# Ordering of the residual-bias add after the plane split in the GpSimd loop of the second graph layer, for groups whose transposes go by DMA

A Trainium2 kernel in raw Bass, reviewed for correctness before it was run.

## The reference

~~~python
import numpy as np
import jax
import jax.numpy as jnp
def _softmax(x, axis=-1):
    return jax.nn.softmax(x, axis=axis)
def _gelu(x):
    return jax.nn.gelu(x, approximate=True)
def _silu(x):
    return jax.nn.silu(x)
def _sigmoid(x):
    return jax.nn.sigmoid(x)
def _layernorm(x, axis=-1, eps=1e-5):
    m = jnp.mean(x, axis=axis, keepdims=True)
    v = jnp.var(x, axis=axis, keepdims=True)
    return (x - m) / jnp.sqrt(v + eps)
def _scatter_add(tgt, idx, src, axis=0):
    return tgt.at[idx].add(src)
def _segment_sum(src, seg, n):
    return jax.ops.segment_sum(src, seg, n)
kernel_name = 'mk_adj_resnorm_d2_adj_768_4b7732'
def setup_inputs(seed: int = 0):
    np.random.seed(seed)
    _w = jnp.asarray
    def _rec_inputs():
        import jax
        import jax.numpy as jnp
        _gk = jax.random.key(seed)
        x = -0.0005963 + 1.001 * jax.random.normal(jax.random.fold_in(_gk, 1), (128, 64, 768), jnp.float32)
        _a = jax.random.bernoulli(jax.random.fold_in(_gk, 2), 0.125, (128, 64, 64))
        _a = jnp.logical_or(_a, jnp.swapaxes(_a, -1, -2))
        _a = jnp.logical_or(_a, jnp.eye(64, dtype=bool))
        adj = _a
        return x, adj
    x, adj = _rec_inputs()
    def _L0_gnn_setup():
        import jax, jax.numpy as jnp
        import numpy as np
        ATT_HEAD = 12
        IN_DIM = 768
        OUT_DIM = IN_DIM // ATT_HEAD
        LEAKY_ALPHA = 0.2
        B, N = (8, 512)
        key = jax.random.key(seed)
        ks = jax.random.split(key, 8)
        feat_in = jax.random.normal(ks[0], (B, N, IN_DIM), dtype=jnp.float32)
        adj = jax.random.randint(ks[1], (B, N, N), 0, 2) > 0
        lim_W = float(np.sqrt(6.0 / (IN_DIM + OUT_DIM)))
        W = jax.random.uniform(ks[2], (ATT_HEAD, IN_DIM, OUT_DIM), minval=-lim_W, maxval=lim_W, dtype=jnp.float32)
        b = jnp.zeros((OUT_DIM,), dtype=jnp.float32)
        lim_w = float(np.sqrt(6.0 / (OUT_DIM + 1)))
        w_src = jax.random.uniform(ks[3], (ATT_HEAD, OUT_DIM, 1), minval=-lim_w, maxval=lim_w, dtype=jnp.float32)
        w_dst = jax.random.uniform(ks[4], (ATT_HEAD, OUT_DIM, 1), minval=-lim_w, maxval=lim_w, dtype=jnp.float32)
        std_H = float(np.sqrt(2.0 / (IN_DIM + IN_DIM)))
        H_w = jax.random.normal(ks[5], (IN_DIM, IN_DIM), dtype=jnp.float32) * std_H
        H_b = jax.random.normal(ks[6], (IN_DIM,), dtype=jnp.float32) * 0.01
        return {'feat_in': feat_in, 'adj': adj, 'W': W, 'b': b, 'w_src': w_src, 'w_dst': w_dst, 'H_w': H_w, 'H_b': H_b}
    _L0_gnn_all = _L0_gnn_setup()
    _L0_gnn_in = {k: v for k, v in _L0_gnn_all.items() if k in ('W', 'b', 'w_src', 'w_dst', 'H_w', 'H_b', )}
    del _L0_gnn_all
    def _L1_gnn_setup():
        import jax, jax.numpy as jnp
        import numpy as np
        B, S, H = (4, 2048, 768)
        NUM_HEADS = 6
        HEAD_SIZE = H // NUM_HEADS
        NEG = -9000000000000000.0
        def _heads(x):
            b, s, _ = x.shape
            return x.reshape(b, s, NUM_HEADS, HEAD_SIZE).transpose(0, 2, 1, 3)
        key = jax.random.key(seed)
        ks = jax.random.split(key, 10)
        seq_inputs = jax.random.normal(ks[0], (B, S, H), dtype=jnp.float32)
        gm = jax.random.randint(ks[1], (B, S, S), 0, 2) > 0
        graph_mask = gm | jnp.eye(S, dtype=bool)[None]
        sc = 1.0 / np.sqrt(H)
        Wq = jax.random.normal(ks[2], (H, H), dtype=jnp.float32) * sc
        bq = jnp.zeros((H,), dtype=jnp.float32)
        Wk = jax.random.normal(ks[3], (H, H), dtype=jnp.float32) * sc
        bk = jnp.zeros((H,), dtype=jnp.float32)
        Wv = jax.random.normal(ks[4], (H, H), dtype=jnp.float32) * sc
        bv = jnp.zeros((H,), dtype=jnp.float32)
        Wf = jax.random.normal(ks[5], (H, H), dtype=jnp.float32) * sc
        bf = jnp.zeros((H,), dtype=jnp.float32)
        return {'seq_inputs': seq_inputs, 'Wq': Wq, 'bq': bq, 'Wk': Wk, 'bk': bk, 'Wv': Wv, 'bv': bv, 'Wf': Wf, 'bf': bf, 'graph_mask': graph_mask}
    _L1_gnn_all = _L1_gnn_setup()
    _L1_gnn_in = {k: v for k, v in _L1_gnn_all.items() if k in ('Wq', 'bq', 'Wk', 'bk', 'Wv', 'bv', 'Wf', 'bf', )}
    del _L1_gnn_all
    return {
        "x": x,
        "adj": adj,
        "L0_gnn_W": _L0_gnn_in["W"],
        "L0_gnn_b": _L0_gnn_in["b"],
        "L0_gnn_w_src": _L0_gnn_in["w_src"],
        "L0_gnn_w_dst": _L0_gnn_in["w_dst"],
        "L0_gnn_H_w": _L0_gnn_in["H_w"],
        "L0_gnn_H_b": _L0_gnn_in["H_b"],
        "L1_gnn_Wq": _L1_gnn_in["Wq"],
        "L1_gnn_bq": _L1_gnn_in["bq"],
        "L1_gnn_Wk": _L1_gnn_in["Wk"],
        "L1_gnn_bk": _L1_gnn_in["bk"],
        "L1_gnn_Wv": _L1_gnn_in["Wv"],
        "L1_gnn_bv": _L1_gnn_in["bv"],
        "L1_gnn_Wf": _L1_gnn_in["Wf"],
        "L1_gnn_bf": _L1_gnn_in["bf"],
    }
def reference(x, adj, L0_gnn_W, L0_gnn_b, L0_gnn_w_src, L0_gnn_w_dst, L0_gnn_H_w, L0_gnn_H_b, L1_gnn_Wq, L1_gnn_bq, L1_gnn_Wk, L1_gnn_bk, L1_gnn_Wv, L1_gnn_bv, L1_gnn_Wf, L1_gnn_bf):
    import jax
    import jax.numpy as jnp
    def _L0_gnn_ref(feat_in, adj, W, b, w_src, w_dst, H_w, H_b):
        import jax, jax.numpy as jnp
        import numpy as np
        ATT_HEAD = 12
        IN_DIM = 768
        OUT_DIM = IN_DIM // ATT_HEAD
        LEAKY_ALPHA = 0.2
        B, N = (8, 512)
        h = jnp.einsum('bnd,ade->bane', feat_in, W)
        th = jnp.tanh(h)
        attn_src = jnp.einsum('bane,aeo->bano', th, w_src)
        attn_dst = jnp.einsum('bane,aeo->bano', th, w_dst)
        attn = attn_src + jnp.swapaxes(attn_dst, 2, 3)
        attn = jnp.where(attn >= 0, attn, LEAKY_ALPHA * attn)
        mask = ~adj[:, None, :, :]
        attn = jnp.where(mask, jnp.float32(-999.0), attn)
        attn = jax.nn.softmax(attn, axis=-1)
        feat_out = jnp.einsum('banm,bame->bane', attn, h) + b
        feat_out = jnp.swapaxes(feat_out, 1, 2).reshape(feat_in.shape[0], feat_in.shape[1], -1)
        feat_out = jax.nn.elu(feat_out)
        gate = jax.nn.sigmoid(feat_in @ H_w.T + H_b)
        return gate * feat_out + (1.0 - gate) * feat_in
    def _L1_gnn_ref(seq_inputs, Wq, bq, Wk, bk, Wv, bv, Wf, bf, graph_mask):
        import jax, jax.numpy as jnp
        import numpy as np
        B, S, H = (4, 2048, 768)
        NUM_HEADS = 6
        HEAD_SIZE = H // NUM_HEADS
        NEG = -9000000000000000.0
        def _heads(x):
            b, s, _ = x.shape
            return x.reshape(b, s, NUM_HEADS, HEAD_SIZE).transpose(0, 2, 1, 3)
        q = _heads(seq_inputs @ Wq + bq)
        k = _heads(seq_inputs @ Wk + bk)
        v = _heads(seq_inputs @ Wv + bv)
        scores = jnp.einsum('bhqd,bhkd->bhqk', q, k) / np.sqrt(HEAD_SIZE)
        bias = jnp.where(graph_mask, 0.0, NEG)[:, None]
        probs = jax.nn.softmax(scores + bias, axis=-1)
        ctx = jnp.einsum('bhqk,bhkd->bhqd', probs, v)
        ctx = ctx.transpose(0, 2, 1, 3).reshape(seq_inputs.shape[0], seq_inputs.shape[1], H)
        return ctx @ Wf + bf
    x = _layernorm(x + _L0_gnn_ref(x, adj, L0_gnn_W, L0_gnn_b, L0_gnn_w_src, L0_gnn_w_dst, L0_gnn_H_w, L0_gnn_H_b), axis=-1)
    x = _layernorm(x + _L1_gnn_ref(x, L1_gnn_Wq, L1_gnn_bq, L1_gnn_Wk, L1_gnn_bk, L1_gnn_Wv, L1_gnn_bv, L1_gnn_Wf, L1_gnn_bf, adj), axis=-1)
    return x
_drawn_inputs = setup_inputs
def setup_inputs(seed=0):
    import zlib
    import numpy as np
    out = dict(_drawn_inputs(seed))
    spreads = {'L0_gnn_b': (0.0, 0.1),
     'L1_gnn_bq': (0.0, 0.286),
     'L1_gnn_bk': (0.0, 2.0),
     'L1_gnn_bv': (0.0, 0.1),
     'L1_gnn_bf': (0.0, 0.1)}
    factors = {'L0_gnn_H_b': 33.86}
    for name, (base, spread) in spreads.items():
        noise = np.random.default_rng([zlib.crc32(name.encode()), seed]).standard_normal(out[name].shape)
        drawn = base * np.exp(spread * noise) if base else spread * noise
        out[name] = jnp.asarray(drawn.astype(out[name].dtype))
    for name, factor in factors.items():
        out[name] = (out[name] * factor).astype(out[name].dtype)
    return out
~~~

## The kernel before

This version failed with a data race:

~~~text
RaceCondition: Single-core race (core 0)
WRITE(x_even_74) without proper synchronization with prior op READ(x_even_74) which is Pool instruction #152, but this WRITE is only synchronized with Pool instructions through #151.
Prior Instruction I-2500 :  PL TensorCopy wait:S[x1_ready]>=5 out=[dt.uint16@planes1_119_set:[[3072, 128], [1, 1536]]] in=[dt.uint16@x_even_74_set:[[3072, 128], [1, 2], [2, 768]]]  update:S[split1_done]++1
Current Instruction I-2503 :  PL TensorTensor out=[dt.float32@x_even_74_set:[[1536, 128], [1, 768]]] in=[dt.float32@x_even_74_set:[[1536, 128], [1, 768]], dt.float32@bf_all_124_set:[[768, 128], [1, 768]]] op=AluOpType.add  update:S[biased]++1
~~~

Parts that the change does not touch are left out, as marked.

~~~python
from contextlib import ExitStack
import concourse.bass as bass
from concourse import mybir
F32 = mybir.dt.float32
F32R = mybir.dt.float32r
U8 = mybir.dt.uint8
U16 = mybir.dt.uint16
I32 = mybir.dt.int32
ALU = mybir.AluOpType
ACT = mybir.ActivationFunctionType
AX_X = mybir.AxisListType.X
P = 128
NODES = 64
D = 768
KC = D // P
HALF = D // 2
HEADS0, E0 = 12, 64
HEADS1, E1 = 6, 128
SCALE1 = float(1.0 / (E1 ** 0.5))
LEAKY = 0.2
MASKED0 = -999.0
MASKED1 = -9000000000000000.0
EPS = 1e-5
RSQRT_SEED = float(0x5F3759DF)
GT = 2
GN = GT * P
# ... lines 27 to 42 left out
RSQRT_STEPS = 13
# ... lines 44 to 52 left out
def two_graph_layers(nc, x, adj, W0, b0, w_src, w_dst, H_t, H_b, Wq, bq, Wk, bk, Wv, bv, Wf, bf, out):
    NT = x.shape[0] // P
    NG = x.shape[0] // GN
    HB = HEADS0 // 2
    EW = E0 + 1
    BLK = 512
    PAIRS = HEADS1 // 2
    PN = 2 * GT
    EARLY = 6
    BY_DMA = 2
    PREFETCH = 14
    feat_rows = nc.dram_tensor("feat_scratch", list(x.shape), F32).ap()
    gate_rows = nc.dram_tensor("gate_scratch", list(x.shape), F32).ap()
    dst_rows = nc.dram_tensor("dst_scratch", [2, P * HEADS0], F32).ap()
# ... lines 67 to 72 left out
    with ExitStack() as ctx:
        def sem(name):
            return ctx.enter_context(nc.semaphore(name))
# ... lines 76 to 78 left out
        MAT = KC * D * 4
# ... lines 80 to 90 left out
        BOTH = 8 * MAT
# ... lines 92 to 97 left out
        S = BOTH + 800 + GT * D * 4
# ... lines 99 to 149 left out
        with ExitStack() as banks0:
            ps_hg = banks0.enter_context(nc.psum_tensor("ps_hg", [P, 3 * BLK], F32))
            ps_t = banks0.enter_context(nc.psum_tensor("ps_t", [P, 2, BLK], F32))
            ps_pv = banks0.enter_context(nc.psum_tensor("ps_pv", [P, 2, BLK], F32))
        ps_k, ps_s, ps_pt, ps_c, ps_a0, ps_a1, ps_a2, ps_q = (
            ctx.enter_context(nc.psum_tensor(name, [P, BLK], F32))
# ... lines 156 to 188 left out
        x1T_done, x1hi_done, x1lo_done = (sem(n) for n in ("x1T_done", "x1hi_done", "x1lo_done"))
        split1_done, turned1, joined1 = (sem(n) for n in ("split1_done", "turned1", "joined1"))
        v_done, v_copied, o_done, o_added = (sem(n) for n in ("v_done", "v_copied", "o_done", "o_added"))
        q_done, q_copied, k_done, k_copied, s_done = (
# ... lines 193 to 202 left out
        def copy_block(copy, buf, t, g, signal):
# ... lines 204 to 206 left out
            copy(out_, src_).then_inc(signal, 1)
        def turn_of(G, t):
            return GT * (G - BY_DMA) + t + 1
        w0_chunks = [(src_, c, raw[:, c, cols], w0_hi[:, c, cols], w0_lo[:, c, cols])
                     for src_, raw, cols in ((W0, w0_raw, slice(0, D)), (H_t, w0_raw, slice(D, 2 * D))) for c in range(KC)]
# ... lines 212 to 216 left out
        def load_chunk(sp, chunk, signal):
            src_, c, raw, _, _ = chunk
            sp.dma_start(raw, src_[c * P:(c + 1) * P, :]).then_inc(signal, 16)
        def w0_round(act, n):
            _, _, raw, hi, _ = w0_chunks[n]
            act.wait_ge(w0_in[n], 16)
            act.copy(hi, raw).then_inc(w0_rounded, 1)
        def w0_rest(dve, n):
            _, _, raw, hi, lo = w0_chunks[n]
            dve.wait_ge(w0_rounded, n + 1)
            dve.tensor_tensor(lo, raw, hi.bitcast(F32), ALU.subtract).then_inc(w0_ready, 1)
        def w1_round(act, n):
            _, _, raw, hi, _ = w1_chunks[n]
            act.wait_ge(w1_in[n], 16)
            act.copy(hi, raw).then_inc(w1_rounded, 1)
        def w1_rest(dve, n):
            _, _, raw, hi, lo = w1_chunks[n]
            dve.wait_ge(w1_rounded, n + 1)
            dve.tensor_tensor(lo, raw, hi.bitcast(F32), ALU.subtract).then_inc(w1_ready, 1)
        @block.sync
        def _(sp):
            def load_x(T):
                sp.dma_start(x_tok[:, :], x_t[T]).then_inc(x_in, 16)
            def load_adj(T):
                sp.dma_start(adj_u8[:, T % 4, :], adj_t[T]).then_inc(adj_in[T % 4], 16)
            def store_gate(T):
                sp.wait_ge(gate_done, 2 * (T + 1))
                sp.dma_start(gate_t[T], gate[:, :]).then_inc(gate_stored, 16)
            def store_feat(T):
                sp.wait_ge(elu_done, T + 1)
                rows = feat_t[T].rearrange("(g n) (half f) -> half n g f", g=2, half=2)
                for half in range(2):
                    sp.dma_start(rows[half], feat[graph(half), :].rearrange("n (g f) -> n g f", g=2)).then_inc(feat_stored, 16)
            def spread_dst(T):
                sp.wait_ge(dst_done, T + 1)
                if T >= 1:
                    sp.wait_ge(sum_done, T)
                sp.dma_start(dst_rows[T % 2].rearrange("(p a) -> p a", p=P), dst[:, :]).then_inc(dst_stored, 16)
                sp.wait_ge(dst_stored, 16 * (T + 1))
                for g in range(2):
                    sp.dma_start(dst_all[graph(g), :],
                                 dst_rows[T % 2][g * D:(g + 1) * D].partition_broadcast(NODES)).then_inc(dst_in, 16)
            def turn_x(T):
                sp.wait_ge(split_done, T - 1)
                if T >= 3:
                    sp.wait_ge(joined, T - 2)
                sp.dma_start_transpose(planesT.rearrange("p h (c n) -> p (h c) n", n=P),
                                       planes.rearrange("p h (c d) -> p (h c) d", d=P)).then_inc(turned, 16)
            load_x(0)
            sp.dma_start(b_less1[:, :], b0.partition_broadcast(P)).then_inc(b_in, 16)
            for n in range(KC):
                load_chunk(sp, w0_chunks[n], w0_in[n])
            sp.wait_ge(xT_done, 1)
            load_x(1)
            for n in range(KC, 2 * KC):
                load_chunk(sp, w0_chunks[n], w0_in[n])
            for T in range(2):
                load_adj(T)
            for out_, row, signal in ((wdst_all, w_dst, wdst_in), (Hb_less1, H_b, Hb_in), (wsrc_all, w_src, wsrc_in)):
                sp.dma_start(out_[:, :], row.partition_broadcast(P)).then_inc(signal, 16)
            sp.wait_ge(xT_done, 2)
            load_x(2)
            for T in range(NT):
                if T >= 1:
                    store_gate(T - 1)
                if T + 2 < NT:
                    turn_x(T + 2)
                    if T + 3 < NT:
                        load_x(T + 3)
                    sp.wait_ge(mask_done, T + 1)
                    load_adj(T + 2)
                spread_dst(T)
                if T >= 2:
                    store_feat(T - 2)
                if T == EARLY - 1:
                    sp.dma_start(x1_tok[0][:, :, :], x_g[0]).then_inc(x1_in[0], 16)
                    for t in range(GT):
                        sp.wait_ge(feat_stored, 32 * (t + 1))
                        sp.wait_ge(gate_stored, 16 * (t + 1))
                        sp.dma_start(feat_first[:, t, :], feat_t[t]).then_inc(fg_first[t], 16)
                        sp.dma_start(gate_first[:, t, :], gate_t[t]).then_inc(fg_first[t], 16)
                if T == NT - 1:
                    sp.wait_ge(joined, NT - 2)
                    for n in range(EARLY_W1 - 2, EARLY_W1):
                        load_chunk(sp, w1_chunks[n], w1_in[n])
                if PREFETCH <= T < PREFETCH + EARLY_W1 - 2:
                    n = T - PREFETCH
                    if n == 0:
                        sp.wait_ge(gated_done, GT)
                        sp.wait_ge(mixed, GT)
                    load_chunk(sp, w1_chunks[n], w1_in[n])
            sp.wait_ge(split_done, NT - 2)
            sp.dma_start(adj1_u8[:, 0], adj_g[0]).then_inc(adj1_in[0], 16)
            sp.dma_start(adj1_u8[:, 1], adj_g[1]).then_inc(adj1_in[1], 16)
            for col, bias in ((bq_col, bq), (bk_col, bk), (bv_col, bv)):
                sp.dma_start(col[:, :], bias).then_inc(cols_in, 16)
            sp.wait_ge(g_done, NT)
            for n in range(EARLY_W1, 4 * KC):
                load_chunk(sp, w1_chunks[n], w1_in[n])
            store_gate(NT - 1)
            store_feat(NT - 2)
            def feat_and_gate(G, t):
                sp.wait_ge(feat_stored, 32 * (GT * G + t + 1))
                sp.wait_ge(gate_stored, 16 * (GT * G + t + 1))
                sp.dma_start(feat_in[:, :], feat_t[GT * G + t]).then_inc(fg_in, 16)
                sp.dma_start(gate_in[:, :], gate_t[GT * G + t]).then_inc(fg_in, 16)
            sp.wait_ge(src_done, NT)
            sp.wait_ge(z_done, NT)
            feat_and_gate(1, 0)
            sp.wait_ge(pt_done, NT)
            sp.dma_start(x1_tok[1][:, :, :], x_g[1]).then_inc(x1_in[1], 16)
            store_feat(NT - 1)
            sp.wait_ge(gate_stored, 16 * NT)
            sp.dma_start(bf_all[:, :], bf.partition_broadcast(P)).then_inc(bf_in, 16)
            sp.wait_ge(mixed, GT + 1)
            feat_and_gate(1, 1)
            def turn_x1(G, t):
                sp.wait_ge(split1_done, turn_of(G, t))
                sp.wait_ge(v_done, 2 * GT * G)
                sp.dma_start_transpose(planes1T[:, t].rearrange("p h (c n) -> p (h c) n", n=P),
                                       planes1[:, t].rearrange("p h (c d) -> p (h c) d", d=P)).then_inc(turned1, 16)
            for G in range(NG):
                s = G % 2
                if BY_DMA <= G + 1 < NG:
                    for t in range(GT):
                        turn_x1(G + 1, t)
                if G + 2 < NG:
                    sp.wait_ge(mixed, GT * (G + 2))
                    if G + 1 >= BY_DMA:
                        sp.wait_ge(turned1, 16 * turn_of(G + 1, GT - 1))
                    feat_and_gate(G + 2, 0)
                for t in range(GT):
                    sp.wait_ge(norm_done, GT * G + t + 1)
                    sp.dma_start(out_g[G][:, t, :], x1_tok[s][:, t, :]).then_inc(stored[s], 16)
                if G + 2 < NG:
                    sp.dma_start(adj1_u8[:, s], adj_g[G + 2]).then_inc(adj1_in[s], 16)
                    sp.wait_ge(stored[s], 16 * GT * (G // 2 + 1))
                    sp.dma_start(x1_tok[s][:, :, :], x_g[G + 2]).then_inc(x1_in[s], 16)
                    sp.wait_ge(mixed, GT * (G + 2) + 1)
                    feat_and_gate(G + 2, 1)
            for s in range(2):
                sp.wait_ge(stored[s], 16 * GT * (NG // 2))
        @block.gpsimd
        def _(pool):
            pool.memset(ones[:, :], 1.0).then_inc(memsets, 1)
            identity(pool, ident[:, :], ones[:, :], memsets, ident_ok)
            def split_x(T):
                pool.wait_ge(x_in, 16 * (T + 1))
                if T >= 3:
                    pool.wait_ge(turned, 16 * (T - 2))
                pool.tensor_copy(planes[:, :, :],
                                 x_tok[:, :].bitcast(U16).rearrange("p (d h) -> p h d", h=2)).then_inc(split_done, 1)
            pool.wait_ge(b_in, 16)
            pool.tensor_scalar(b_less1[:, :], b_less1[:, :], -1.0, None, ALU.add).then_inc(memsets, 1)
            def gated(G, t, feat_, gate_):
                pool.wait_ge(x1_in[G % 2], 16 * (G // 2 + 1))
                if G == 0:
                    pool.wait_ge(fg_first[t], 32)
                else:
                    pool.wait_ge(fg_in, 32 * (GT * (G - 1) + t + 1))
                pool.tensor_tensor(feat_, feat_, x1_tok[G % 2][:, t, :], ALU.subtract).then_inc(delta_done, 1)
                pool.wait_ge(delta_done, GT * G + t + 1)
                pool.tensor_tensor(feat_, feat_, gate_, ALU.mult).then_inc(gated_done, 1)
            for T in range(NT):
                if T + 2 < NT:
                    split_x(T + 2)
                if T == 0:
                    pool.wait_ge(wsrc_in, 16)
                pool.wait_ge(thdst_done, T + 1)
                pool.wait_ge(ident_ok, 1)
                if T >= 1:
                    pool.wait_ge(src_done, T)
                pool.tensor_tensor(th_src[:, :], th[:, :], wsrc_all[:, :], ALU.mult).then_inc(thsrc_done, 1)
                if EARLY <= T < EARLY + GT:
                    t = T - EARLY
                    gated(0, t, feat_first[:, t, :], gate_first[:, t, :])
            pool.wait_ge(src_done, NT)
            pool.wait_ge(split_done, NT - 2)
            pool.memset(probs1T[:, :, :, :], 0.0).then_inc(bd_zero, 1)
            for t in range(GT):
                gated(1, t, feat_in[:, :], gate_in[:, :])
            pool.wait_ge(bf_in, 16)
            def split_x1(G, t):
                pool.wait_ge(x1_ready, GT * G + t + 1)
                pool.tensor_copy(planes1[:, t], x1_tok[G % 2][:, t, :].bitcast(U16).rearrange("p (d h) -> p h d", h=2)
                                 ).then_inc(split1_done, 1)
            def join_x1(G, t):
                pool.wait_ge(turned1, 16 * turn_of(G, t))
                raw = x1T_raw[:, :, t * P:(t + 1) * P].bitcast(U16).rearrange("p c (n h) -> p h c n", h=2)
                for h in range(2):
                    ins = pool.tensor_copy(raw[:, h], planes1T[:, t, h].rearrange("p (c n) -> p c n", n=P))
                ins.then_inc(joined1, 1)
            for G in range(NG):
                s = G % 2
                if G < BY_DMA:
                    pool.wait_ge(x1T_done, 3 * (G + 1))
                else:
                    for t in range(GT):
                        split_x1(G, t)
                for t in range(GT):
                    pool.tensor_tensor(x1_tok[s][:, t, :], x1_tok[s][:, t, :], bf_all[:, :], ALU.add).then_inc(biased, 1)
                if G >= BY_DMA:
                    for t in range(GT):
                        join_x1(G, t)
                if 1 <= G < NG - 1:
                    for t in range(GT):
                        gated(G + 1, t, feat_in[:, :], gate_in[:, :])
        @block.scalar
        def _(act):
            def round_x(T):
                if T < 2:
                    act.wait_ge(xT_done, T + 1)
                    act.copy(xT[:, T % 2, 0, :, :].rearrange("p (b c) n -> p b (c n)", b=2),
                             banks(ps_t)).then_inc(hi_done, 1)
                    return
                act.wait_ge(turned, 16 * (T - 1))
                act.wait_ge(g_done, T - 1)
                act.copy(xT_raw[:, T % 2, 1].rearrange("p c n -> p (c n)").bitcast(U16).rearrange("p (d h) -> p h d", h=2),
                         planesT[:, :, :]).then_inc(joined, 1)
                act.wait_ge(joined, T - 1)
                act.copy(xT[:, T % 2, 0, :, :], xT_raw[:, T % 2, 1, :, :]).then_inc(hi_done, 1)
            def copy_probs(T):
                act.wait_ge(pt_done, T + 1)
                if T >= 1:
                    act.wait_ge(pv_done, T)
                for parity in range(2):
                    for g in range(2):
                        out_ = probsT[graph(g), :, :].rearrange("p (b c two) n -> p b c two n", b=2, two=2)
                        pair = banks(ps_t)[graph(parity), :, :].rearrange("p b (c n) -> p b c n", c=KC // 2)
                        ins = act.copy(out_[:, :, :, parity, :], pair[:, :, :, graph(g)])
                ins.then_inc(ptc_done, 1)
            def gate_of(T):
                act.wait_ge(z_done, T + 1)
                act.activation(gate[:, :], gate[:, :], ACT.Tanh, scale=0.5).then_inc(gate_done, 1)
                act.wait_ge(gate_done, 2 * T + 1)
                act.activation(gate[:, :], gate[:, :], ACT.Copy, scale=0.5, bias=0.5).then_inc(gate_done, 1)
            def mask_of(T):
                act.wait_ge(adj_in[T % 4], 16 * (T // 4 + 1))
                if T >= 2:
                    act.wait_ge(masked_done, T - 1)
                act.activation(not_adj[:, T % 2, :], adj_u8[:, T % 4, :], ACT.Copy, scale=-1.0, bias=1.0).then_inc(mask_done, 1)
            def tanh_h(T):
                act.wait_ge(h_done, T + 1)
                if T >= 1:
                    act.wait_ge(thdst_done, T)
                    act.wait_ge(thsrc_done, T)
                act.activation(th[:, :], ps_hg[:, 0:D], ACT.Tanh).then_inc(tanh_done, 1)
            def exp_scores(T):
                act.wait_ge(shift_done, T + 1)
                act.activation(probs[:, :], logits[:, :], ACT.Exp).then_inc(exp_done, 1)
            def elu_exp(T):
                act.wait_ge(att_done, T + 1)
                if T >= 1:
                    act.wait_ge(feat_stored, 32 * T)
                act.activation(feat[:, :], att[:, :], ACT.Relu, scale=-1.0, bias=-1.0).then_inc(relu_done, 1)
                act.wait_ge(relu_done, T + 1)
                act.activation(feat[:, :], feat[:, :], ACT.Exp, scale=-1.0).then_inc(eexp_done, 1)
            round_x(0)
            for n in range(2 * KC):
                w0_round(act, n)
            for T in range(NT):
                if T >= 2:
                    copy_probs(T - 2)
                if T >= 1:
                    gate_of(T - 1)
                if T == 0:
                    round_x(1)
                    tanh_h(0)
                    mask_of(0)
                    continue
                mask_of(T)
                if T + 1 < NT:
                    round_x(T + 1)
                tanh_h(T)
                if T >= 1:
                    exp_scores(T - 1)
                if T >= 2:
                    elu_exp(T - 2)
                if PREFETCH < T <= PREFETCH + EARLY_W1 - 2:
                    w1_round(act, T - PREFETCH - 1)
            for n in range(EARLY_W1 - 2, EARLY_W1):
                w1_round(act, n)
            def round_x1(G):
                for n in range(3):
                    if G < BY_DMA:
                        act.wait_ge(x1T_done, 3 * G + n + 1)
                        src_ = ps_x[n][:, :].rearrange("p (c n) -> p c n", c=2)
                    else:
                        act.wait_ge(joined1, turn_of(G, GT - 1))
                        src_ = x1T_raw[:, 2 * n:2 * n + 2, :]
                    act.copy(x1T_hi[:, 2 * n:2 * n + 2, :], src_).then_inc(x1hi_done, 1)
            def heads_out(dst_, ps, col, j, signal):
                for h in range(2):
                    a = 2 * j + h
                    act.activation(dst_[h], ps[:, h * GN:(h + 1) * GN], ACT.Identity,
                                   bias=col[:, a:a + 1]).then_inc(signal, 1)
            def bias_of_mask(G):
                act.wait_ge(adj1_in[G % 2], 16 * (G // 2 + 1))
                if G >= 1:
                    act.wait_ge(logit_done, PAIRS * G)
                act.activation(mask[:, :, :], adj1_u8[:, G % 2], ACT.Copy, scale=-MASKED1, bias=MASKED1).then_inc(bias_mask, 1)
            def q_out(G, j):
                act.wait_ge(q_done, PAIRS * G + j + 1)
                heads_out([qT[:, j % 2, h, :] for h in range(2)], ps_q, bq_col, j, q_copied)
            def k_out(G, j):
                act.wait_ge(k_done, PAIRS * G + j + 1)
                heads_out([kT[:, h, :] for h in range(2)], ps_k, bk_col, j, k_copied)
            def exps(G, j):
                act.wait_ge(max1_done, PAIRS * G + j + 1)
                for k in range(PN):
                    act.activation(scores_sb[:, k, :], scores_sb[:, k, :], ACT.Exp, bias=neg_max1[:, k:k + 1],
                                   accum_out=row_sum1[:, k:k + 1]).then_inc(exp1_done, 1)
            def value_out(G, k):
                n = v_order[k]
                act.wait_ge(v_done, 2 * GT * G + k + 1)
                act.copy(v_tok[:, n // 2, (n % 2) * HALF:(n % 2 + 1) * HALF],
                         ps_a[v_bank[k]][:, 0:HALF]).then_inc(v_copied, 1)
            def probs_out(G, j):
                act.wait_ge(pt1_done, PAIRS * G + j + 1)
                for g in range(2):
                    copy_block(act.copy, (G + j) % 2, 0, g, ptc_act)
            def context_hi(G, j):
                act.wait_ge(c_done, PAIRS * G + j + 1)
                heads_out([cT_hi[:, 2 * j + h, :] for h in range(2)], ps_ctx[j], bv_col, j, c_hi)
            act.wait_ge(g_done, NT)
            round_x1(0)
            copy_probs(NT - 2)
            gate_of(NT - 1)
            act.wait_ge(cols_in, 48)
            act.wait_ge(thsrc_done, NT)
            q_out(0, 0)
            bias_of_mask(0)
            exp_scores(NT - 1)
            for n in range(3):
                w1_round(act, EARLY_W1 + n)
            k_out(0, 0)
            elu_exp(NT - 2)
            copy_probs(NT - 1)
            for n in range(3, KC):
                w1_round(act, EARLY_W1 + n)
            for G in range(NG):
                if G >= 1:
                    bias_of_mask(G)
                    q_out(G, 0)
                    k_out(G, 0)
                q_out(G, 1)
                exps(G, 0)
                k_out(G, 1)
                q_out(G, 2)
                if G == 0:
                    elu_exp(NT - 1)
                    act.wait_ge(bd_zero, 1)
                probs_out(G, 0)
                exps(G, 1)
                if G == 0:
                    for n in range(KC, KC + 3):
                        w1_round(act, EARLY_W1 + n)
                k_out(G, 2)
                if G == 0:
                    act.wait_ge(pv_done, NT)
                value_out(G, 0)
                probs_out(G, 1)
                exps(G, 2)
                value_out(G, 1)
                value_out(G, 2)
                if G == 0:
                    for n in range(KC + 3, 2 * KC):
                        w1_round(act, EARLY_W1 + n)
                    act.wait_ge(feat_stored, 32 * NT)
                    act.wait_ge(gate_stored, 16 * NT)
                context_hi(G, 0)
                probs_out(G, 2)
                value_out(G, 3)
                context_hi(G, 1)
                context_hi(G, 2)
                if G + 1 < NG:
                    round_x1(G + 1)
        @block.vector
        def _(dve):
            def rest_x(T):
                dve.wait_ge(hi_done, T + 1)
                if T < 2:
                    dve.tensor_tensor(xT[:, T % 2, 1, :, :].rearrange("p (b c) n -> p b (c n)", b=2), banks(ps_t),
                                      xT[:, T % 2, 0, :, :].bitcast(F32).rearrange("p (b c) n -> p b (c n)", b=2),
                                      ALU.subtract).then_inc(lo_done, 1)
                else:
                    dve.tensor_tensor(xT[:, T % 2, 1, :, :], xT_raw[:, T % 2, 1, :, :],
                                      xT[:, T % 2, 0, :, :].bitcast(F32), ALU.subtract).then_inc(lo_done, 1)
            def softmax_scores(T):
                dve.wait_ge(dst_in, 32 * (T + 1))
                dve.wait_ge(src_done, T + 1)
                if T >= 1:
                    dve.wait_ge(pt_done, T)
                dve.tensor_tensor(per_head(logits[:, :], HEADS0), dst_all[:, :].rearrange("p (m a) -> p a m", a=HEADS0),
                                  over(src[:, T % 2, :], HEADS0, NODES), ALU.add).then_inc(sum_done, 1)
                dve.wait_ge(sum_done, T + 1)
                dve.scalar_tensor_tensor(out=logits[:, :], in0=logits[:, :], scalar=LEAKY, in1=logits[:, :],
                                         op0=ALU.mult, op1=ALU.max).then_inc(leaky_done, 1)
                dve.wait_ge(leaky_done, T + 1)
                dve.wait_ge(mask_done, T + 1)
                dve.copy_predicated(
# ... lines 618 to 733 left out
            def rest_x1(G):
                for n in range(3):
                    dve.wait_ge(x1hi_done, 3 * G + n + 1)
                    src_ = (ps_x[n][:, :].rearrange("p (c n) -> p c n", c=2) if G < BY_DMA
                            else x1T_raw[:, 2 * n:2 * n + 2, :])
                    dve.tensor_tensor(x1T_lo[:, 2 * n:2 * n + 2, :], src_,
# ... lines 740 to 779 left out
            for G in range(NG):
# ... lines 781 to 816 left out
                context_lo(G, 2)
                if G + 1 < BY_DMA:
                    rest_x1(G + 1)
                dve.wait_ge(biased, GT * (G + 1))
                for n in range(2 * GT):
# ... lines 822 to 826 left out
                    ins = dve.bn_stats(stats[:, t, n % 2, :], x_)
                    if n == 1 and BY_DMA <= G + 1 < NG:
                        rest_x1(G + 1)
                ins.then_inc(stat_done, 1)
# ... lines 831 to 840 left out
        def _(pe):
# ... lines 842 to 1015 left out
            for G in range(NG):
# ... lines 1017 to 1042 left out
                value(G, 3)
                if G + 1 < BY_DMA:
                    transpose_x1(G + 1)
                last_contexts(G)
# ... lines 1047 to 1049 left out
def kernel(x, adj, L0_gnn_W, L0_gnn_b, L0_gnn_w_src, L0_gnn_w_dst, L0_gnn_H_w, L0_gnn_H_b, L1_gnn_Wq, L1_gnn_bq,
# ... lines 1051 to 1054 left out
    B, N, _ = x.shape
# ... lines 1056 to 1072 left out
    args = [nc.dram_tensor(n, a.shape, mybir.dt.from_np(a.dtype), kind="ExternalInput").ap()
            for n, a in arrays.items()]
    args.append(nc.dram_tensor("out", (B * N, D), F32, kind="ExternalOutput").ap())
# ... lines 1076 to 1079 left out
~~~

## The change

From group `BY_DMA` on, the second layer transposes its input by DMA: GpSimd splits each fp32 tile of `x1_tok` into two 16-bit planes, SP transposes them, and GpSimd joins the result into `x1T_raw`. GpSimd also adds `bf_all` to the same `x1_tok` tile in place, as the residual plus output bias. The change makes each add wait until the split of that tile has finished reading, using the `split1_done` count that SP already uses. Groups 0 and 1 are transposed on TensorE and keep their `x1T_done` wait.

~~~diff
--- before.py
+++ after.py
@@ -413,8 +413,10 @@
                 else:
                     for t in range(GT):
                         split_x1(G, t)
                 for t in range(GT):
+                    if G >= BY_DMA:
+                        pool.wait_ge(split1_done, turn_of(G, t))
                     pool.tensor_tensor(x1_tok[s][:, t, :], x1_tok[s][:, t, :], bf_all[:, :], ALU.add).then_inc(biased, 1)
                 if G >= BY_DMA:
                     for t in range(GT):
                         join_x1(G, t)
~~~

## The check

The check is the build for the chip, then a run in the instruction-level simulator with its race detector on. The run must end, and the outputs must be finite and agree with the reference within bounds. The ways it can end:

A. it passes
B. a data race: two accesses to the same memory (SBUF, PSUM or DRAM) that nothing orders, a PSUM bank conflict among them
C. a semaphore race: a wait that different increments can meet, or an increment or clear that is not ordered with a wait and can change what the wait sees
D. deadlock or hang: instructions wait on each other for ever, whether the build finds the cycle, the simulator stops, or the run times out
E. NaN or inf turns up in an output or on the way
F. wrong values: finite, but they differ from the reference by more than the check allows
G. a read of memory that was never written or still holds another tile's data, or an access out of bounds
H. the build refuses the kernel: no space, an operand or instruction that the hardware rules do not allow, or a check of the builder such as low-precision accumulation
I. the chip stops the program with an error

## The review, before the run

With 8192 rows, NG is 32 and NT is 64, so the DMA path runs for G = 2 to 31.

**The reported race.** `split_x1(G, t)` reads `x1_tok[G % 2][:, t, :]`, and the add writes it on the same engine. The new `pool.wait_ge(split1_done, turn_of(G, t))` asks for 1 and 2 at G = 2, then 3 and 4 at G = 3. Each split increments once, all on Pool, so count n means split n is done. Both splits are issued before either wait, so Pool cannot block itself. Groups 0 and 1 stay covered by `x1T_done`. This race is closed.

**`planes1`.** Pool writes it and the transpose reads it after `split1_done`. Pool rewrites it for G+1 only after `join_x1(G, t)` waited on `turned1`. Safe if that count identifies the transfer.

**`planes1T` and `x1T_raw` across groups.** `turn_x1(G, t)` waits for `v_done >= 2 * GT * G`, so every value matmul of G-1 is done. Those matmuls need the hi and lo parts, hence ACT's `joined1` wait and DVE's reads of `x1T_raw`. Reuse is ordered transitively, and so is the rewrite of `x1T_hi` and `x1T_lo`.

**`joined1`.** Only the second copy of a join increments, on one engine in order. ACT waits for `turn_of(G, GT - 1)`, which covers both tiles. The two copies write interleaved halfwords that do not overlap.

**Deadlock.** The earlier run already got past `x1_ready` 5 and 6 at G = 2, so DVE signals group 2 before the `rest_x1(2)` inside its `bn_stats` loop for G = 1. The chain split, turn, join, round, rest then moves forward, and `v_done` 8 does not need that loop to finish. `fg_in` reaches 96 and 128 for group 2 as `gated` expects.

**Numerics.** The split, transpose and join are 16-bit copies with matching `(d h)` and `(n h)` layouts. uint16 values survive an fp32 path exactly.

**`turned1`, the place that deserves the least trust.** SP issues `turn_x1(G + 1, t)` for t = 0 and 1 in a row:

- The second call waits for `split1_done` and `v_done`, neither of which says the first transpose completed. Pool issues both splits before any join, so nothing else separates them.
- Both transfers can be in flight, and each adds 16 to `turned1`.
- Pool waits in `join_x1(G, t)` with `pool.wait_ge(turned1, 16 * turn_of(G, t))`. For G = 2, t = 0 that is 16, while up to 32 may be arriving.
- Increments of the t = 1 transfer can help meet 16 while part of `planes1T[:, 0]` has not landed.

The Trainium skill's page "DMA: Bandwidth & Descriptors" says that two DMAs on one queue do not complete in order, and that a count shared by two in-flight DMAs does not tell which has landed.

The rest of the kernel avoids this shape. `w0_in[n]`, `w1_in[n]` and `adj_in[T % 4]` give concurrent loads their own semaphores. `cols_in` waits for the full 48, and `fg_in` for both DMAs of a pair. Layer 0's `turned` is kept serial by `sp.wait_ge(joined, T - 2)`. SP's own wait on `turn_of(G + 1, GT - 1)` is a full total and is sound. Only Pool's t = 0 wait is partial.

The earlier run stopped at the add, before any `join_x1`, so this wait has not yet been exercised. A checker that follows DMA completion without queue order should reject it as an ambiguous semaphore. One that treats SP's DMAs as FIFO would let it through. The repair is one semaphore per t, or waiting for the pair's total before the first join.

The SBUF overlays are in the omitted lines. `planes1` was already written without complaint, and later writers sit behind `v_done`, so aliasing is a smaller risk.

Chances: A 0.31, B 0.11, C 0.48, D 0.03, E 0.01, F 0.03, G 0.01, H 0.01, I 0.01.

Forecast: C

## The result

The version failed with a semaphore race.

~~~text
SemaphoreRace: Pool (I-2508) waits for semaphore $210 turned1 >= 16, which can be met by SP (I-1301) (incremented it to 16) and also by SP (I-1304) (incremented it to 32): on hardware the wait may pass after either.
~~~

## The repair

A later version passed the same check. Against the failing version:

~~~diff
--- before.py
+++ after.py
@@ -181,19 +181,20 @@
         w1_rounded, w1_ready = sem("w1_rounded"), sem("w1_ready")
         cols_in, bf_in, bd_zero = (sem(n) for n in ("cols_in", "bf_in", "bd_zero"))
         x1_in = [sem(f"x1_in{s}") for s in range(2)]
         adj1_in = [sem(f"adj1_in{s}") for s in range(2)]
         stored = [sem(f"stored{s}") for s in range(2)]
         fg_first = [sem(f"fg_first{t}") for t in range(GT)]
         fg_in, delta_done, gated_done, mixed = (sem(n) for n in ("fg_in", "delta_done", "gated_done", "mixed"))
         in_stat, in_mv, in_newton, x1_ready = (sem(n) for n in ("in_stat", "in_mv", "in_newton", "x1_ready"))
         x1T_done, x1hi_done, x1lo_done = (sem(n) for n in ("x1T_done", "x1hi_done", "x1lo_done"))
-        split1_done, turned1, joined1 = (sem(n) for n in ("split1_done", "turned1", "joined1"))
+        split1_done, joined1 = (sem(n) for n in ("split1_done", "joined1"))
+        turned1 = [sem(f"turned1_{t}") for t in range(GT)]
         v_done, v_copied, o_done, o_added = (sem(n) for n in ("v_done", "v_copied", "o_done", "o_added"))
         q_done, q_copied, k_done, k_copied, s_done = (
             sem(n) for n in ("q_done", "q_copied", "k_done", "k_copied", "s_done"))
         bias_mask, logit_done, max1_done, exp1_done, inv1_done, probs_done = (
             sem(n) for n in ("bias_mask", "logit_done", "max1_done", "exp1_done", "inv1_done", "probs_done"))
         pt1_done, ptc_act, ptc_dve, c_done, c_hi, c_lo = (
             sem(n) for n in ("pt1_done", "ptc_act", "ptc_dve", "c_done", "c_hi", "c_lo"))
         biased, stat_done, mv_done, newton, norm_done = (
             sem(n) for n in ("biased", "stat_done", "mv_done", "newton", "norm_done"))
@@ -328,28 +329,29 @@
             store_feat(NT - 1)
             sp.wait_ge(gate_stored, 16 * NT)
             sp.dma_start(bf_all[:, :], bf.partition_broadcast(P)).then_inc(bf_in, 16)
             sp.wait_ge(mixed, GT + 1)
             feat_and_gate(1, 1)
             def turn_x1(G, t):
                 sp.wait_ge(split1_done, turn_of(G, t))
                 sp.wait_ge(v_done, 2 * GT * G)
                 sp.dma_start_transpose(planes1T[:, t].rearrange("p h (c n) -> p (h c) n", n=P),
-                                       planes1[:, t].rearrange("p h (c d) -> p (h c) d", d=P)).then_inc(turned1, 16)
+                                       planes1[:, t].rearrange("p h (c d) -> p (h c) d", d=P)).then_inc(turned1[t], 16)
             for G in range(NG):
                 s = G % 2
                 if BY_DMA <= G + 1 < NG:
                     for t in range(GT):
                         turn_x1(G + 1, t)
                 if G + 2 < NG:
                     sp.wait_ge(mixed, GT * (G + 2))
                     if G + 1 >= BY_DMA:
-                        sp.wait_ge(turned1, 16 * turn_of(G + 1, GT - 1))
+                        for t in range(GT):
+                            sp.wait_ge(turned1[t], 16 * (G + 2 - BY_DMA))
                     feat_and_gate(G + 2, 0)
                 for t in range(GT):
                     sp.wait_ge(norm_done, GT * G + t + 1)
                     sp.dma_start(out_g[G][:, t, :], x1_tok[s][:, t, :]).then_inc(stored[s], 16)
                 if G + 2 < NG:
                     sp.dma_start(adj1_u8[:, s], adj_g[G + 2]).then_inc(adj1_in[s], 16)
                     sp.wait_ge(stored[s], 16 * GT * (G // 2 + 1))
                     sp.dma_start(x1_tok[s][:, :, :], x_g[G + 2]).then_inc(x1_in[s], 16)
                     sp.wait_ge(mixed, GT * (G + 2) + 1)
@@ -395,19 +397,19 @@
             pool.memset(probs1T[:, :, :, :], 0.0).then_inc(bd_zero, 1)
             for t in range(GT):
                 gated(1, t, feat_in[:, :], gate_in[:, :])
             pool.wait_ge(bf_in, 16)
             def split_x1(G, t):
                 pool.wait_ge(x1_ready, GT * G + t + 1)
                 pool.tensor_copy(planes1[:, t], x1_tok[G % 2][:, t, :].bitcast(U16).rearrange("p (d h) -> p h d", h=2)
                                  ).then_inc(split1_done, 1)
             def join_x1(G, t):
-                pool.wait_ge(turned1, 16 * turn_of(G, t))
+                pool.wait_ge(turned1[t], 16 * (G + 1 - BY_DMA))
                 raw = x1T_raw[:, :, t * P:(t + 1) * P].bitcast(U16).rearrange("p c (n h) -> p h c n", h=2)
                 for h in range(2):
                     ins = pool.tensor_copy(raw[:, h], planes1T[:, t, h].rearrange("p (c n) -> p c n", n=P))
                 ins.then_inc(joined1, 1)
             for G in range(NG):
                 s = G % 2
                 if G < BY_DMA:
                     pool.wait_ge(x1T_done, 3 * (G + 1))
                 else:
~~~

## Why

**The fault.** Both transposes of a group signal one semaphore, and a consumer waits on a partial count of it. In the failing version `turn_x1(G, t)` ends in `.then_inc(turned1, 16)` for t = 0 and t = 1. SP issues the two in a row through `turn_x1(G + 1, t)`. Before each it waits only for `split1_done` and `v_done`, so nothing makes the second transpose wait until the first has landed.

Pool waits in `join_x1(G, t)` with `pool.wait_ge(turned1, 16 * turn_of(G, t))`, where `turn_of` is `GT * (G - BY_DMA) + t + 1`.

**The arithmetic.** The value 16 arises only at G = 2, t = 0, because `turn_of(2, 0)` = 2 * 0 + 0 + 1 = 1. So I-2508 carries the wait of the first join. The first two increments of `turned1` come from SP's trip G = 1, which issues `turn_x1(2, 0)` and `turn_x1(2, 1)`. These are I-1301, raising the count to 16, and I-1304, raising it to 32. The two numbers between them fit the second call's two waits.

Pool runs both `split1_done` increments before any join, so both transposes can be in flight when Pool waits for 16. Increments of the second can help reach 16; the tool's message says that the wait may pass after either transfer.

The same shape recurs in every later group: at G = 3 the t = 0 wait is for 48 while 48 and 64 may both be arriving. The t = 1 wait is for the pair's total and is sound.

**Relation to the change.** The added `pool.wait_ge(split1_done, turn_of(G, t))` did not cause this. The ambiguous wait was already in the earlier version. That run stopped at the bias add, which stands ahead of `join_x1` in Pool's program. The new wait removed the first report, and the run then reached the join.

**The repair.** Three lines cure it together:

- `turned1 = [sem(f"turned1_{t}") for t in range(GT)]` gives each t its own semaphore.
- `.then_inc(turned1[t], 16)` signals it.
- `pool.wait_ge(turned1[t], 16 * (G + 1 - BY_DMA))` asks for 16 at G = 2 and 32 at G = 3, one increment per group.

Two transposes on the same semaphore must also stay apart. SP's reworked wait, `sp.wait_ge(turned1[t], 16 * (G + 2 - BY_DMA))`, does this in the printed code. After issuing group G + 1's pair, SP waits for both to land before its next trip issues the next pair. The old form of that wait was already a full total and was not at fault. It changes because `turned1` became a list.

This is a real cure, since `turned1[t]` is now raised only by the transfers that fill `planes1T[:, t]`, and SP's wait keeps those apart. Dropping `turned1` from the `split1_done, joined1` line is bookkeeping.

**Not settled.** No run shows whether the failing version would have computed wrong values. Waiting for the pair's total before the first join should also remove the ambiguity (not run).

## On a chip

Probably real harm: Pool could join `planes1T[:, 0]` while part of it still holds old bytes, giving silently wrong values in `x1T_raw`. This rests on the Trainium skill's page "DMA: Bandwidth & Descriptors", which says DMAs on one queue need not complete in order and reports stale reads on trn2 when two in-flight DMAs shared a semaphore. No run of this kernel on a chip is shown.

## The review in hindsight

The review forecast C and named the wait the tool later reported. The deciding step was to ask what orders SP's two transposes: "The second call waits for `split1_done` and `v_done`, neither of which says the first transpose completed." It then set the count against the wait: "For G = 2, t = 0 that is 16, while up to 32 may be arriving." It also separated this partial wait from SP's full total on the same semaphore, which it correctly called sound.

It noticed that the earlier run had stopped before any join, so the absence of a report there proved nothing about `turned1`. The new wait itself was checked and closed, and the search went on past it into code the change left alone.

The remaining doubt was whether the checker treats SP's DMAs as finishing in order. The code alone could not answer that, and the tool message does. The first of its two suggested repairs, one semaphore per t, is the one that passed.

## What to carry to other kernels

When a change clears the first report of a checker, read on from that point: the waits behind it may not have been exercised yet. For every semaphore raised by DMAs, list which transfers can be in flight together and compare their total with each wait. When transfers on one semaphore can be in flight together, a wait that counts some of them and not the others does not say which transfer landed. Give each in-flight slot its own semaphore, or wait for the full total, and make the issuer wait for that slot's earlier transfer to land before it reuses the slot's semaphore. Whether the slot's buffers may be overwritten by then is a separate check.
